# Final feed-forward stage: PSUM bank assignment for transposes and token spreads, PE issue order, and the range of pipeline steps

A Trainium2 kernel in raw Bass, reviewed for correctness before it was run.

## The reference

~~~python
import numpy as np
import jax
import jax.numpy as jnp
def _softmax(x, axis=-1):
    return jax.nn.softmax(x, axis=axis)
def _gelu(x):
    return jax.nn.gelu(x, approximate=True)
def _silu(x):
    return jax.nn.silu(x)
def _sigmoid(x):
    return jax.nn.sigmoid(x)
def _layernorm(x, axis=-1, eps=1e-05):
    m = jnp.mean(x, axis=axis, keepdims=True)
    v = jnp.var(x, axis=axis, keepdims=True)
    return (x - m) / jnp.sqrt(v + eps)
def _scatter_add(tgt, idx, src, axis=0):
    return tgt.at[idx].add(src)
def _segment_sum(src, seg, n):
    return jax.ops.segment_sum(src, seg, n)
kernel_name = 'mk_xattn_ffn_d2_seqx_r8_e1b8ba'
def setup_inputs(seed: int=0):
    np.random.seed(seed)
    _w = jnp.asarray
    def _rec_inputs():
        import jax
        import jax.numpy as jnp
        _rk = jax.random.key(seed)
        x = 7.22e-05 + 1 * jax.random.normal(jax.random.fold_in(_rk, 1), (8, 128, 128), jnp.float32)
        _lenS = 128 - jax.random.randint(jax.random.fold_in(_rk, 7), (8,), 0, max(1, 128 // 4) + 1, jnp.int32)
        _lenS2 = 120 - jax.random.randint(jax.random.fold_in(_rk, 8), (8,), 0, max(1, 120 // 4) + 1, jnp.int32)
        _ctx_1024P = jax.random.normal(jax.random.fold_in(_rk, 11), (8, 16, 128), jnp.float32)
        _ctx_1024c = jax.random.dirichlet(jax.random.fold_in(_rk, 511), 0.3 * jnp.ones((16,), jnp.float32), (8, 120))
        _ctx_1024t = jnp.einsum('bsk,bkd->bsd', _ctx_1024c, _ctx_1024P)
        _ctx_1024t = _ctx_1024t * jax.lax.rsqrt(jnp.mean(jnp.square(_ctx_1024t)) + 1e-12) * 0.953939
        ctx_1024 = 4.13588e-05 + 0.999923 * (_ctx_1024t + 0.3 * jax.random.normal(jax.random.fold_in(_rk, 611), (8, 120, 128), jnp.float32))
        return (x, ctx_1024)
    x, ctx_1024 = _rec_inputs()
    def _L0_xattn_setup():
        import jax, jax.numpy as jnp
        import numpy as np
        EMBED_DIM = 128
        NUM_HEADS = 16
        HEAD_DIM = EMBED_DIM // NUM_HEADS
        B, L = (4, 256)
        NEG_INF = jnp.float32(-1e+30)
        def _split_heads(x):
            b, l, _ = x.shape
            return x.reshape(b, l, NUM_HEADS, HEAD_DIM).transpose(0, 2, 1, 3)
        key = jax.random.key(seed)
        ks = jax.random.split(key, 11)
        s = 1.0 / np.sqrt(EMBED_DIM)
        d = {'query': jax.random.normal(ks[0], (B, L, EMBED_DIM), jnp.float32), 'key': jax.random.normal(ks[1], (B, L, EMBED_DIM), jnp.float32), 'value': jax.random.normal(ks[2], (B, L, EMBED_DIM), jnp.float32), 'Wq': jax.random.uniform(ks[3], (EMBED_DIM, EMBED_DIM), jnp.float32, -s, s), 'bq': jax.random.uniform(ks[4], (EMBED_DIM,), jnp.float32, -s, s), 'Wk': jax.random.uniform(ks[5], (EMBED_DIM, EMBED_DIM), jnp.float32, -s, s), 'bk': jax.random.uniform(ks[6], (EMBED_DIM,), jnp.float32, -s, s), 'Wv': jax.random.uniform(ks[7], (EMBED_DIM, EMBED_DIM), jnp.float32, -s, s), 'bv': jax.random.uniform(ks[8], (EMBED_DIM,), jnp.float32, -s, s), 'Wo': jax.random.uniform(ks[9], (EMBED_DIM, EMBED_DIM), jnp.float32, -s, s), 'bo': jax.random.uniform(ks[10], (EMBED_DIM,), jnp.float32, -s, s)}
        return d
    _L0_xattn_all = _L0_xattn_setup()
    _L0_xattn_in = {k: v for k, v in _L0_xattn_all.items() if k in ('Wq', 'bq', 'Wk', 'bk', 'Wv', 'bv', 'Wo', 'bo')}
    del _L0_xattn_all
    def _L0_ffn_setup():
        import jax, jax.numpy as jnp
        import numpy as np
        HIDDEN = 128
        INNER = 512
        def _weight_quant(w):
            scale = 1.0 / jnp.clip(jnp.mean(jnp.abs(w)), 1e-05)
            wq = jnp.clip(jnp.round(w * scale), -1.0, 1.0) / scale
            return w + jax.lax.stop_gradient(wq - w)
        def _act_quant(x):
            scale = 127.0 / jnp.clip(jnp.max(jnp.abs(x), axis=-1, keepdims=True), 1e-05)
            xq = jnp.clip(jnp.round(x * scale), -128.0, 127.0) / scale
            return x + jax.lax.stop_gradient(xq - x)
        def _bitlinear(x, w):
            return jnp.einsum('bsi,oi->bso', _act_quant(x), _weight_quant(w))
        key = jax.random.key(seed)
        k0, k1, k2, k3 = jax.random.split(key, 4)
        x = jax.random.normal(k0, (4, 256, HIDDEN), dtype=jnp.float32)
        w_gate = jax.random.normal(k1, (INNER, HIDDEN), dtype=jnp.float32) / np.sqrt(HIDDEN)
        w_up = jax.random.normal(k2, (INNER, HIDDEN), dtype=jnp.float32) / np.sqrt(HIDDEN)
        w_down = jax.random.normal(k3, (HIDDEN, INNER), dtype=jnp.float32) / np.sqrt(INNER)
        return {'x': x, 'w_gate': w_gate, 'w_up': w_up, 'w_down': w_down}
    _L0_ffn_all = _L0_ffn_setup()
    _L0_ffn_in = {k: v for k, v in _L0_ffn_all.items() if k in ('w_gate', 'w_up', 'w_down')}
    del _L0_ffn_all
    def _L1_xattn_setup():
        import jax, jax.numpy as jnp
        import numpy as np
        HIDDEN = 128
        NUM_HEADS = 16
        HEAD_DIM = HIDDEN // NUM_HEADS
        SCALE = 1.0 / float(np.sqrt(HEAD_DIM))
        key = jax.random.key(seed)
        ks = jax.random.split(key, 10)
        B, SQ, SKV = (2, 256, 512)
        init = 0.02
        return {'query_states': jax.random.normal(ks[0], (B, SQ, HIDDEN), dtype=jnp.float32), 'key_value_states': jax.random.normal(ks[1], (B, SKV, HIDDEN), dtype=jnp.float32), 'Wq': jax.random.normal(ks[2], (HIDDEN, HIDDEN), dtype=jnp.float32) * init, 'bq': jnp.zeros((HIDDEN,), dtype=jnp.float32), 'Wk': jax.random.normal(ks[3], (HIDDEN, HIDDEN), dtype=jnp.float32) * init, 'bk': jnp.zeros((HIDDEN,), dtype=jnp.float32), 'Wv': jax.random.normal(ks[4], (HIDDEN, HIDDEN), dtype=jnp.float32) * init, 'bv': jnp.zeros((HIDDEN,), dtype=jnp.float32), 'Wo': jax.random.normal(ks[5], (HIDDEN, HIDDEN), dtype=jnp.float32) * init, 'bo': jnp.zeros((HIDDEN,), dtype=jnp.float32)}
    _L1_xattn_all = _L1_xattn_setup()
    _L1_xattn_in = {k: v for k, v in _L1_xattn_all.items() if k in ('Wq', 'bq', 'Wk', 'bk', 'Wv', 'bv', 'Wo', 'bo')}
    del _L1_xattn_all
    def _L1_ffn_setup():
        import jax, jax.numpy as jnp
        import numpy as np
        LORA_DIM = 16
        LORA_TOKEN_INDEX = 1
        B, S, D, H = (4, 256, 128, 512)
        key = jax.random.key(seed)
        ks = jax.random.split(key, 6)
        x = jax.random.normal(ks[0], (B, S, D), dtype=jnp.float32)
        W1 = jax.random.normal(ks[1], (H, D), dtype=jnp.float32) * 0.02
        b1 = jnp.zeros((H,), dtype=jnp.float32)
        W2 = jax.random.normal(ks[2], (D, H), dtype=jnp.float32) * 0.02
        b2 = jnp.zeros((D,), dtype=jnp.float32)
        scale = jnp.asarray(0.001, dtype=jnp.float32)
        return {'x': x, 'W1': W1, 'b1': b1, 'W2': W2, 'b2': b2, 'scale': scale}
    _L1_ffn_all = _L1_ffn_setup()
    _L1_ffn_in = {k: v for k, v in _L1_ffn_all.items() if k in ('W1', 'b1', 'W2', 'b2', 'scale')}
    del _L1_ffn_all
    return {'x': x, 'ctx_1024': ctx_1024, 'L0_xattn_Wq': _L0_xattn_in['Wq'], 'L0_xattn_bq': _L0_xattn_in['bq'], 'L0_xattn_Wk': _L0_xattn_in['Wk'], 'L0_xattn_bk': _L0_xattn_in['bk'], 'L0_xattn_Wv': _L0_xattn_in['Wv'], 'L0_xattn_bv': _L0_xattn_in['bv'], 'L0_xattn_Wo': _L0_xattn_in['Wo'], 'L0_xattn_bo': _L0_xattn_in['bo'], 'L0_ffn_w_gate': _L0_ffn_in['w_gate'], 'L0_ffn_w_up': _L0_ffn_in['w_up'], 'L0_ffn_w_down': _L0_ffn_in['w_down'], 'L1_xattn_Wq': _L1_xattn_in['Wq'], 'L1_xattn_bq': _L1_xattn_in['bq'], 'L1_xattn_Wk': _L1_xattn_in['Wk'], 'L1_xattn_bk': _L1_xattn_in['bk'], 'L1_xattn_Wv': _L1_xattn_in['Wv'], 'L1_xattn_bv': _L1_xattn_in['bv'], 'L1_xattn_Wo': _L1_xattn_in['Wo'], 'L1_xattn_bo': _L1_xattn_in['bo'], 'L1_ffn_W1': _L1_ffn_in['W1'], 'L1_ffn_b1': _L1_ffn_in['b1'], 'L1_ffn_W2': _L1_ffn_in['W2'], 'L1_ffn_b2': _L1_ffn_in['b2'], 'L1_ffn_scale': _L1_ffn_in['scale']}
def reference(x, ctx_1024, L0_xattn_Wq, L0_xattn_bq, L0_xattn_Wk, L0_xattn_bk, L0_xattn_Wv, L0_xattn_bv, L0_xattn_Wo, L0_xattn_bo, L0_ffn_w_gate, L0_ffn_w_up, L0_ffn_w_down, L1_xattn_Wq, L1_xattn_bq, L1_xattn_Wk, L1_xattn_bk, L1_xattn_Wv, L1_xattn_bv, L1_xattn_Wo, L1_xattn_bo, L1_ffn_W1, L1_ffn_b1, L1_ffn_W2, L1_ffn_b2, L1_ffn_scale):
    import jax
    import jax.numpy as jnp
    def _L0_xattn_ref(query, key, value, Wq, bq, Wk, bk, Wv, bv, Wo, bo):
        import jax, jax.numpy as jnp
        import numpy as np
        EMBED_DIM = 128
        NUM_HEADS = 16
        HEAD_DIM = EMBED_DIM // NUM_HEADS
        B, L = (4, 256)
        NEG_INF = jnp.float32(-1e+30)
        def _split_heads(x):
            b, l, _ = x.shape
            return x.reshape(b, l, NUM_HEADS, HEAD_DIM).transpose(0, 2, 1, 3)
        q = _split_heads(query @ Wq.T + bq)
        k = _split_heads(key @ Wk.T + bk)
        v = _split_heads(value @ Wv.T + bv)
        scores = jnp.einsum('bhqd,bhkd->bhqk', q, k) / np.sqrt(HEAD_DIM)
        q_len, k_len = (query.shape[1], key.shape[1])
        causal = jnp.triu(jnp.ones((q_len, k_len), jnp.bool_), k=1)
        scores = jnp.where(causal[None, None], NEG_INF, scores)
        attn = jax.nn.softmax(scores, axis=-1)
        out = jnp.einsum('bhqk,bhkd->bhqd', attn, v)
        out = out.transpose(0, 2, 1, 3).reshape(query.shape[0], q_len, EMBED_DIM)
        return out @ Wo.T + bo
    def _L0_ffn_ref(x, w_gate, w_up, w_down):
        import jax, jax.numpy as jnp
        import numpy as np
        HIDDEN = 128
        INNER = 512
        def _weight_quant(w):
            scale = 1.0 / jnp.clip(jnp.mean(jnp.abs(w)), 1e-05)
            wq = jnp.clip(jnp.round(w * scale), -1.0, 1.0) / scale
            return w + jax.lax.stop_gradient(wq - w)
        def _act_quant(x):
            scale = 127.0 / jnp.clip(jnp.max(jnp.abs(x), axis=-1, keepdims=True), 1e-05)
            xq = jnp.clip(jnp.round(x * scale), -128.0, 127.0) / scale
            return x + jax.lax.stop_gradient(xq - x)
        def _bitlinear(x, w):
            return jnp.einsum('bsi,oi->bso', _act_quant(x), _weight_quant(w))
        gate = jax.nn.silu(_bitlinear(x, w_gate))
        up = _bitlinear(x, w_up)
        return _bitlinear(gate * up, w_down)
    def _L1_xattn_ref(query_states, key_value_states, Wq, bq, Wk, bk, Wv, bv, Wo, bo):
        import jax, jax.numpy as jnp
        import numpy as np
        HIDDEN = 128
        NUM_HEADS = 16
        HEAD_DIM = HIDDEN // NUM_HEADS
        SCALE = 1.0 / float(np.sqrt(HEAD_DIM))
        B, SQ, _ = query_states.shape
        _, SKV, _ = key_value_states.shape
        q = query_states @ Wq.T + bq
        k = key_value_states @ Wk.T + bk
        v = key_value_states @ Wv.T + bv
        q = q.reshape(B, SQ, NUM_HEADS, HEAD_DIM).transpose(0, 2, 1, 3) * SCALE
        k = k.reshape(B, SKV, NUM_HEADS, HEAD_DIM).transpose(0, 2, 1, 3)
        v = v.reshape(B, SKV, NUM_HEADS, HEAD_DIM).transpose(0, 2, 1, 3)
        scores = jnp.einsum('bhqd,bhkd->bhqk', q, k)
        attn = jax.nn.softmax(scores, axis=-1)
        ctx = jnp.einsum('bhqk,bhkd->bhqd', attn, v)
        ctx = ctx.transpose(0, 2, 1, 3).reshape(B, SQ, HIDDEN)
        return ctx @ Wo.T + bo
    def _L1_ffn_ref(x, W1, b1, W2, b2, scale):
        import jax, jax.numpy as jnp
        import numpy as np
        LORA_DIM = 16
        LORA_TOKEN_INDEX = 1
        B, S, D, H = (4, 256, 128, 512)
        Bx, Sx, Dx = x.shape
        Hx = W1.shape[0]
        lt = jax.lax.dynamic_slice_in_dim(x, LORA_TOKEN_INDEX, LORA_DIM, axis=1)
        even = lt[:, ::2, :]
        odd = lt[:, 1::2, :]
        m1 = (even[:, :4, :, None] * odd[:, :4, None, :]).reshape(Bx, Hx, Dx)
        m2 = (even[:, 4:, :, None] * odd[:, 4:, None, :]).reshape(Bx, Dx, Hx)
        h = jnp.einsum('bsd,hd->bsh', x, W1) + scale * jnp.einsum('bsd,bhd->bsh', x, m1) + b1
        h = jax.nn.gelu(h, approximate=False)
        out = jnp.einsum('bsh,oh->bso', h, W2) + scale * jnp.einsum('bsh,boh->bso', h, m2) + b2
        return out
    x = x + _L0_xattn_ref(_layernorm(x, axis=-1), ctx_1024, ctx_1024, L0_xattn_Wq, L0_xattn_bq, L0_xattn_Wk, L0_xattn_bk, L0_xattn_Wv, L0_xattn_bv, L0_xattn_Wo, L0_xattn_bo)
    x = x + _L0_ffn_ref(_layernorm(x, axis=-1), L0_ffn_w_gate, L0_ffn_w_up, L0_ffn_w_down)
    x = x + _L1_xattn_ref(_layernorm(x, axis=-1), ctx_1024, L1_xattn_Wq, L1_xattn_bq, L1_xattn_Wk, L1_xattn_bk, L1_xattn_Wv, L1_xattn_bv, L1_xattn_Wo, L1_xattn_bo)
    x = x + _L1_ffn_ref(_layernorm(x, axis=-1), L1_ffn_W1, L1_ffn_b1, L1_ffn_W2, L1_ffn_b2, L1_ffn_scale)
    return x
_drawn_inputs = setup_inputs
def setup_inputs(seed=0):
    import zlib
    import numpy as np
    out = dict(_drawn_inputs(seed))
    spreads = {'L1_xattn_bq': (0.0, 2.0),
     'L1_xattn_bk': (0.0, 2.0),
     'L1_xattn_bv': (0.0, 0.373),
     'L1_xattn_bo': (0.0, 0.1),
     'L1_ffn_b1': (0.0, 0.348),
     'L1_ffn_b2': (0.0, 0.1)}
    factors = {'L0_xattn_bq': 24.888, 'L0_xattn_bk': 64.0, 'L1_xattn_Wq': 8.0, 'L1_xattn_Wk': 8.0}
    for name, (base, spread) in spreads.items():
        noise = np.random.default_rng([zlib.crc32(name.encode()), seed]).standard_normal(out[name].shape)
        drawn = base * np.exp(spread * noise) if base else spread * noise
        out[name] = jnp.asarray(drawn.astype(out[name].dtype))
    for name, factor in factors.items():
        out[name] = (out[name] * factor).astype(out[name].dtype)
    return out
~~~

## The kernel before

This version passed the check below.

Parts that the change does not touch are left out, as marked.

~~~python
from contextlib import ExitStack
import numpy as np
import concourse.bass as bass
from concourse import mybir
ALU = mybir.AluOpType
ACT = mybir.ActivationFunctionType
AX = mybir.AxisListType
F32 = mybir.dt.float32
F16 = mybir.dt.float16
BF16 = mybir.dt.bfloat16
B, S, D = 8, 128, 128
KK = 120
H, HD = 16, 8
L = 2
R = 32
G = H * R // 128
PER = H // G
LG = L * G
VW = HD + 1
INNER = 512
NC = INNER // 128
SCALE = 1.0 / float(np.sqrt(HD))
EPS = 1e-5
ROUND = 1.5 * 2.0 ** 23
TINY = 1e-5
QMAX = 127.0
ODD, EVEN = 2, 1
QR = 3
PR = 4
NP = 8
PAIR_ROWS = 32
W_KV, W_Q, W_O = 0, 512, 768
BI_KV, BI_Q, BI_O, BI_2, BI_S = 0, 512, 768, 1024, 1152
BI_N = 1153
ONCE = ("project_kv turn_k copy_ks hi_k split_k bias_kv stats_ffn gate_h hidden norm_ffn x_max x_step x_inverse x_scales x_round "
        "h_max h_step h_inverse h_scale h_round down_residual scale_h copy_xqt tanh copy_hqt rstd_ffn turn_xq gate_up turn_hq down").split()
SINGLE = "weight_means weight_scales clip_weights scale_weights weight_sums".split()
ORDER = {"pool": [["clear_shift", 3], ["split_q", 3], ["split_k", 4], ["rstd", 4], ["rstd_ffn", -1], ["add_bias", 0]], "act": [["copy_ov", -1], ["exp", 0, 0], ["exp", 0, 1], ["copy_xnt", 3], ["scale_h", -3], ["copy_qsa", 2], ["exp", 0, 2], ["hi_q", 3], ["copy_ks", 3], ["copy_ot", -1], ["copy_xqt", -2], ["exp", 0, 3], ["hi_k", 4], ["tanh", -2], ["copy_hqt", -3], ["scale_weights", 2]], "dve": [["clip_weights", 1], ["copy_qsb", 0], ["norm_ffn", -2], ["row_max", 1, 0], ["norm", 3], ["x_max", -2], ["down_residual", -4], ["row_max", 1, 1], ["x_step", -2], ["h_max", -3], ["x_inverse", -2], ["h_step", -3], ["divide", -1], ["h_inverse", -3], ["x_scales", -2], ["x_round", -2], ["h_scale", -3], ["row_max", 1, 2], ["scale_q", 3], ["h_round", -3], ["row_max", 1, 3], ["shift", 1], ["weight_means", 3], ["weight_scales", 2], ["bias_kv", 4], ["residual", -1], ["stats", 4], ["stats_ffn", -1], ["gate_h", -2], ["hidden", -2]], "pe": [["pass_a", 1, 0], ["pass_a", 1, 1], ["pass_b", 0, 0], ["pass_b", 0, 1], ["turn_ov", -1], ["turn_xn", 3], ["values", 0, 0], ["pass_a", 1, 2], ["turn_qa", 2], ["pass_b", 0, 2], ["project_q", 3], ["values", 0, 1], ["pass_a", 1, 3], ["turn_o", -1], ["pass_b", 0, 3], ["turn_k", 3], ["project_kv", 4], ["turn_xq", -2], ["values", 0, 2], ["project_o", -1], ["gate_up", -2], ["turn_qb", 1], ["values", 0, 3], ["turn_hq", -3], ["down", -3], ["weight_sums", 3]]}
def build(nc, x_in, ctx_t, w_att, w_ffn0, w_ffn1, bias_row, b1_col, id32, id16, idbf, mask_a, mask_b, out):
    with ExitStack() as ctx:
        def sb(name, shape, dt=F32):
            return ctx.enter_context(nc.sbuf_tensor(name, shape, dt))
        def ps(name, shape, dt=F32):
            return ctx.enter_context(nc.psum_tensor(name, shape, dt))
        def sem(name):
            return ctx.enter_context(nc.semaphore(name))
# ... lines 47 to 52 left out
        bias = sb("bias", [128, BI_N])
        b1c = sb("b1c", [128, NC])
        i32 = sb("i32", [128, 128])
        i16 = sb("i16", [128, 128], F16)
        ibf = sb("ibf", [128, 128], BF16)
# ... lines 58 to 71 left out
        rs = sb("rs", [128, 2])
        xn = sb("xn", [128, 2, D])
        xnt = sb("xnt", [128, 2, 128])
        qf = sb("qf", [128, 2, D])
        qx = sb("qx", [128, QR, H, R], F16)
# ... lines 77 to 106 left out
        hq = sb("hq", [128, 2, INNER], BF16)
        hqt = sb("hqt", [128, 2, NC, 128], BF16)
        xh = sb("xh", [PAIR_ROWS, 2, D], F16)
        xl = sb("xl", [PAIR_ROWS, 2, D], F16)
        osc = sb("osc", [128, 2, NP])
        w1e = sb("w1e", [128, 2, INNER])
        w2e = sb("w2e", [128, 2, NC, D])
        ht = sb("ht", [128, 2, NC, 128])
        psA = ps("psA", [128, 2, 512])
        psB = ps("psB", [128, 2, 512])
        psO = ps("psO", [128, 512])
        psT = ps("psT", [128, 512], F16)
        psK = ps("psK", [128, 512])
        psX = ps("psX", [128, 128])
        d_x0, d_x1, d_ctx0, d_ctx1, d_wkv, d_wqo, d_bias, d_id, d_mask = (sem(n) for n in (
            "d_x0", "d_x1", "d_ctx0", "d_ctx1", "d_wkv", "d_wqo", "d_bias", "d_id", "d_mask"))
# ... lines 123 to 125 left out
            "s_init", "s_kzero0", "s_kzero1", "s_bqs", "s_ozero"))
        s_kv, s_kf, s_khi, s_kx, s_vx, s_kt, s_ks = (sem(n) for n in (
            "s_kv", "s_kf", "s_khi", "s_kx", "s_vx", "s_kt", "s_ks"))
        s_st, s_mv, s_ve, s_rs, s_xn = (sem(n) for n in ("s_st", "s_mv", "s_ve", "s_rs", "s_xn"))
        s_tx, s_xnt, s_q, s_qf, s_qz, s_qhi, s_qx = (sem(n) for n in (
            "s_tx", "s_xnt", "s_q", "s_qf", "s_qz", "s_qhi", "s_qx"))
        s_qta, s_qsa, s_a, s_max, s_mhi, s_shift = (sem(n) for n in (
            "s_qta", "s_qsa", "s_a", "s_max", "s_mhi", "s_shift"))
        s_qtb, s_qsb, s_b, s_exp, s_pv, s_ov, s_tov = (sem(n) for n in (
            "s_qtb", "s_qsb", "s_b", "s_exp", "s_pv", "s_ov", "s_tov"))
        s_rec, s_on, s_to, s_ot, s_yo, s_xb = (sem(n) for n in ("s_rec", "s_on", "s_to", "s_ot", "s_yo", "s_xb"))
        s_x1, s_x2, s_x3, s_x4 = (sem(n) for n in ("s_x1", "s_x2", "s_x3", "s_x4"))
        s_ws, s_wt, s_wm, s_wr, s_wc, s_wq = (sem(n) for n in ("s_ws", "s_wt", "s_wm", "s_wr", "s_wc", "s_wq"))
        s_fst, s_fmv, s_fve, s_frs = (sem(n) for n in ("s_fst", "s_fmv", "s_fve", "s_frs"))
        s_xr, s_xmax, s_xa, s_xinv, s_xsc, s_xs2, s_xr2, s_xq, s_tq, s_xqt = (sem(n) for n in (
            "s_xr", "s_xmax", "s_xa", "s_xinv", "s_xsc", "s_xs2", "s_xr2", "s_xq", "s_tq", "s_xqt"))
        s_g, s_u, s_th, s_gate, s_h, s_hmax, s_ha, s_hinv, s_hsc = (sem(n) for n in (
            "s_g", "s_u", "s_th", "s_gate", "s_h", "s_hmax", "s_ha", "s_hinv", "s_hsc"))
        s_hr, s_hq, s_thq, s_hqt, s_yd = (sem(n) for n in ("s_hr", "s_hq", "s_thq", "s_hqt", "s_yd"))
        s_xh, s_xl, s_eb, s_osc, s_w1e, s_w2e, s_hp, s_ht, s_y1 = (sem(n) for n in (
            "s_xh", "s_xl", "s_eb", "s_osc", "s_w1e", "s_w2e", "s_hp", "s_ht", "s_y1"))
        STEPS = range(-4, L * B + 2)
        def at(step, j, *args, n=L * B):
            if 0 <= j < n:
                step(j, *args)
        block = ctx.enter_context(nc.Block())
        @block.sync
        def _(sp):
            xv = x_in.rearrange("b s d -> s b d")
            sp.dma_start(x[:, 0:2, :], xv[:, 0:2, :]).then_inc(d_x0, 16)
            sp.dma_start(ctxt[:, 0:2 * KK], ctx_t[:, 0:2 * KK]).then_inc(d_ctx0, 16)
            sp.dma_start(watt[:, W_KV:W_Q], w_att[:, W_KV:W_Q]).then_inc(d_wkv, 16)
            sp.dma_start(watt[:, W_Q:1024], w_att[:, W_Q:1024]).then_inc(d_wqo, 16)
            sp.dma_start(ctxt[:, 2 * KK:B * KK], ctx_t[:, 2 * KK:B * KK]).then_inc(d_ctx1, 16)
            sp.dma_start(x[:, 2:B, :], xv[:, 2:B, :]).then_inc(d_x1, 16)
            sp.dma_start(wf0[:, :, :], w_ffn0.rearrange("p (a n) -> p a n", a=3)).then_inc(d_wf0, 16)
            sp.dma_start(wf1[:, :, :], w_ffn1.rearrange("p (a n) -> p a n", a=2)).then_inc(d_wf1, 16)
            sp.dma_start(b1c[:, :], b1_col).then_inc(d_b1, 16)
            for b in range(B):
                if b < B // 2:
                    sp.wait_ge(s_kzero0, b + 1)
                else:
                    sp.wait_ge(s_kzero1, b - B // 2 + 1)
                sp.wait_ge(s_ks, b + 1)
# ... lines 170 to 177 left out
        def _(pool):
# ... lines 179 to 206 left out
            def add_bias(k):
                b = k % B
                if k < B:
                    pool.wait_ge(d_x0 if b < 2 else d_x1, 16)
                    pool.wait_ge(d_bias, 16)
                else:
                    pool.wait_ge(s_x2 if k < 2 * B else s_x3, b + 1)
                col = (BI_O, BI_O + D, BI_2)[k // B]
                pool.tensor_tensor(xb[:, b, :], x[:, b, :], bias[:, col:col + D], ALU.add).then_inc(s_xb, 1)
# ... lines 216 to 224 left out
            fns = locals()
            for t in STEPS:
                for fn, off, *a in ORDER["pool"]:
                    at(fns[fn], t + off, *a, n=B if fn in ONCE else 1 if fn in SINGLE else L * B)
            for b in range(B):
                k = 2 * B + b
                rstd(k)
                pool.wait_ge(s_xn, k + 1)
                if b >= 2:
                    pool.wait_ge(s_eb, b - 1)
                pool.tensor_copy(xh[:, b % 2, :], xn[0:PAIR_ROWS, k % 2, :]).then_inc(s_xh, 1)
                pool.wait_ge(s_xh, b + 1)
                pool.tensor_tensor(xl[:, b % 2, :], xn[0:PAIR_ROWS, k % 2, :], xh[:, b % 2, :],
                                   ALU.subtract).then_inc(s_xl, 1)
                add_bias(k)
        @block.scalar
        def _(act):
            act.dma_start(bias[:, :], bias_row.to_broadcast([128, BI_N])).then_inc(d_bias, 16)
            act.dma_start(i32[:, :], id32).then_inc(d_id, 16)
            act.dma_start(i16[:, :], id16).then_inc(d_id, 16)
            act.dma_start(ibf[:, :], idbf).then_inc(d_id, 16)
            act.dma_start(maska[:, :], mask_a).then_inc(d_mask, 16)
            act.dma_start(maskb[:, :], mask_b).then_inc(d_mask, 16)
            def scale_weights(_):
                act.wait_ge(s_wr, 1)
                act.wait_ge(s_init, 7)
                for w in range(3):
                    act.activation(wtmp[:, w, :], wf0[:, w, :], ACT.Identity, bias=magic[:, :],
                                   scale=wrec[:, w:w + 1]).then_inc(s_wt, 1)
            def copy_xnt(k):
                act.wait_ge(s_tx, k + 1)
                if k >= 2:
                    act.wait_ge(s_q, min(k - 1, L * B))
                if k >= 2 * B + 2:
                    act.wait_ge(s_hp, k - 2 * B - 1)
                    act.wait_ge(s_osc, k - 2 * B - 1)
                act.copy(xnt[:, k % 2, :], psX[:, :]).then_inc(s_xnt, 1)
            def hi_k(b):
                act.wait_ge(s_kf, b + 1)
                act.wait_ge(s_init, 7)
                if b >= 2:
                    act.wait_ge(s_kt, b - 1)
                k = kf[:, b % 2, :].rearrange("p (h d) -> p h d", d=HD)
                parts = kx[:, b % 2, :, :].rearrange("p h (c d) -> p h c d", d=HD)
                act.copy(parts[:, :, 0:3:2, :], k.unsqueeze(2).to_broadcast([KK, L * H, 2, HD])).then_inc(s_khi, 1)
            def copy_ks(b):
                act.wait_ge(s_kt, b + 1)
                if b >= 2:
                    act.wait_ge(d_kbd[b % 2], 64 * (b // 2))
                act.copy(ks[:, b % 2, :], psK[:, :].bitcast(F16)[:, 0:LG * KK]).then_inc(s_ks, 1)
            def hi_q(j):
                act.wait_ge(s_qf, j + 1)
                act.wait_ge(s_init, 7)
                if j >= QR:
                    act.wait_ge(s_qtb, j - QR + 1)
                q = qf[:, j % 2, :].rearrange("p (h d) -> p h d", d=HD)
                parts = qx[:, j % QR, :, :].rearrange("p h (c d) -> p h c d", d=HD)
                act.copy(parts[:, :, 0:2, :], q.unsqueeze(2).to_broadcast([128, H, 2, HD])).then_inc(s_qhi, 1)
            def copy_qsa(j):
                act.wait_ge(s_qta, j + 1)
                act.copy(qsa[:, j % 2, :, :], psT[:, :].rearrange("p (g s) -> p g s", g=G)).then_inc(s_qsa, 1)
            def exp(j, g):
                u = G * j + g
# ... lines 288 to 291 left out
            def copy_ov(j):
                act.wait_ge(s_pv, G * (j + 1))
                if j >= 2:
                    act.wait_ge(s_tov, j - 1)
                act.copy(ov[:, j % 2, :, :], psO[:, :].rearrange("p (g s) -> p g s", g=G)).then_inc(s_ov, 1)
            def copy_ot(j):
                act.wait_ge(s_to, j + 1)
                if j >= 2:
                    act.wait_ge(s_yo, j - 1)
                act.copy(ot[:, j % 2, :], psX[:, :]).then_inc(s_ot, 1)
            def copy_xqt(b):
                act.wait_ge(s_tq, b + 1)
                if b >= 2:
                    act.wait_ge(s_u, b - 1)
                act.copy(xqt[:, b % 2, :], psT[:, 0:128].bitcast(BF16)).then_inc(s_xqt, 1)
            def tanh(b):
                act.wait_ge(s_g, b + 1)
                act.wait_ge(s_xsc, b + 1)
                if b >= 2:
                    act.wait_ge(s_gate, b - 1)
                act.activation(th[:, b % 2, :], psA[:, 0, :], ACT.Tanh, scale=xsc[:, b % 2, 0:1]).then_inc(s_th, 1)
            def scale_h(b):
                act.wait_ge(s_hinv, b + 1)
# ... lines 315 to 318 left out
            def copy_hqt(b):
                act.wait_ge(s_thq, b + 1)
                if b >= 2:
                    act.wait_ge(s_yd, b - 1)
                act.copy(hqt[:, b % 2, :, :],
                         psT[:, :].bitcast(BF16).rearrange("p (c s) -> p c s", c=NC)).then_inc(s_hqt, 1)
            fns = locals()
            for t in STEPS:
                for fn, off, *a in ORDER["act"]:
                    at(fns[fn], t + off, *a, n=B if fn in ONCE else 1 if fn in SINGLE else L * B)
            def gelu(b):
                act.wait_ge(s_hp, b + 1)
                if b == 0:
                    act.wait_ge(d_b1, 16)
                if b >= 2:
                    act.wait_ge(s_y1, b - 1)
                for c in range(NC):
                    act.activation(ht[:, b % 2, c, :], psB[:, b % 2, c * 128:(c + 1) * 128], ACT.Gelu,
                                   bias=b1c[:, c:c + 1]).then_inc(s_ht, 1)
# ... lines 338 to 343 left out
        def _(dve):
            dve.memset(psO[:, :], 0.0).then_inc(s_ozero, 1)
            for b in range(B // 2):
                dve.memset(kbd[:, b, :, :].rearrange("p i n -> p (i n)").bitcast(F32), 0.0).then_inc(s_kzero0, 1)
            def stats(k):
                b = k % B
                if k < B:
                    dve.wait_ge(d_x0 if b < 2 else d_x1, 16)
                else:
                    dve.wait_ge(s_x2 if k < 2 * B else s_x3, b + 1)
                dve.bn_stats(st[:, k % 2, :], x[:, b, :]).then_inc(s_st, 1)
                dve.wait_ge(s_st, k + 1)
# ... lines 356 to 361 left out
            def norm(k):
                b = k % B
                dve.wait_ge(s_rs, k + 1)
                if k >= 2:
                    dve.wait_ge(s_tx, k - 1)
                if k >= 2 * B + 2:
                    dve.wait_ge(s_xl, k - 2 * B - 1)
                dve.tensor_scalar(xn[:, k % 2, :], x[:, b, :], mv[:, k % 2, 0:1], rs[:, k % 2:k % 2 + 1],
                                  ALU.subtract, ALU.mult).then_inc(s_xn, 1)
            def bias_kv(b):
# ... lines 372 to 374 left out
                if b >= 2:
                    dve.wait_ge(s_kx, b - 1)
                dve.tensor_tensor(kf[:, b % 2, :], psK[0:KK, 0:256], bias[0:KK, BI_KV:BI_KV + 256],
                                  ALU.add).then_inc(s_kf, 1)
                if b == 0:
                    dve.wait_ge(s_init, 7)
                dve.tensor_tensor(vx[:, b, :, 0:HD], psK[0:KK, 256:512].rearrange("p (h d) -> p h d", d=HD),
                                  bias[0:KK, BI_KV + 256:BI_KV + 512].rearrange("p (h d) -> p h d", d=HD),
                                  ALU.add).then_inc(s_vx, 1)
# ... lines 384 to 395 left out
            def row_max(j, g):
                u = G * j + g
                dve.wait_ge(s_a, u + 1)
                dve.tensor_reduce(mx[:, j % 2, PER * g:PER * (g + 1)],
                                  psA[:, u % 2, 0:PER * KK].rearrange("p (i k) -> p i k", i=PER),
                                  AX.X, ALU.max).then_inc(s_max, 1)
            def shift(j):
                dve.wait_ge(s_max, G * (j + 1))
# ... lines 404 to 408 left out
            def copy_qsb(j):
                dve.wait_ge(s_qtb, j + 1)
                dve.tensor_copy(qsb[:, j % 2, :, :],
                                psT[:, :].rearrange("p (g s) -> p g s", g=G)).then_inc(s_qsb, 1)
            def divide(j):
                o = psK[:, :].rearrange("p (h v) -> p h v", v=R)
                dve.wait_ge(s_tov, j + 1)
                dve.reciprocal(rec[:, j % 2, :], o[:, :, HD]).then_inc(s_rec, 1)
# ... lines 417 to 422 left out
            def residual(k):
# ... lines 424 to 426 left out
                dve.wait_ge(s_xb, k + 1)
                dve.tensor_tensor(x[:, b, :], psX[:, :], xb[:, b, :], ALU.add).then_inc(done, 1)
            def weight_means(_):
                dve.wait_ge(d_wf0, 16)
                dve.tensor_reduce(wsum[:, :], wf0[:, :, :], AX.X, ALU.add,
                                  apply_absolute_value=True).then_inc(s_ws, 1)
            def weight_scales(_):
                dve.wait_ge(s_wm, 1)
                dve.tensor_scalar(wmc[:, :], psK[:, 0:3], 1.0 / (INNER * D), TINY,
                                  ALU.mult, ALU.max).then_inc(s_ws, 1)
                dve.wait_ge(s_ws, 2)
                dve.tensor_scalar(whalf[:, 0:1], wmc[:, 0:1], 0.5, None, ALU.mult).then_inc(s_ws, 1)
                dve.tensor_copy(whalf[:, 1:3], wmc[:, 1:3]).then_inc(s_ws, 1)
                dve.reciprocal(wrec[:, :], wmc[:, :]).then_inc(s_wr, 1)
            def clip_weights(_):
                dve.wait_ge(s_wt, 3)
                dve.tensor_scalar(wtmp2[:, :, :], wtmp[:, :, :], ROUND, 1.0, ALU.subtract, ALU.min).then_inc(s_wc, 1)
                dve.wait_ge(s_wc, 1)
                dve.tensor_scalar(wq[:, :, :], wtmp2[:, :, :], -1.0, None, ALU.max).then_inc(s_wq, 1)
            def norm_ffn(b):
                r = b % 2
# ... lines 448 to 450 left out
            def x_max(b):
                dve.wait_ge(s_xr, b + 1)
                dve.tensor_reduce(xa[:, b % 2, 0:1], xr[:, b % 2, :], AX.X, ALU.max,
                                  apply_absolute_value=True).then_inc(s_xmax, 1)
            def x_step(b):
                dve.wait_ge(s_xmax, b + 1)
                dve.tensor_scalar(xa[:, b % 2, 1:2], xa[:, b % 2, 0:1], TINY, 1.0 / QMAX,
                                  ALU.max, ALU.mult).then_inc(s_xa, 1)
            def x_inverse(b):
                dve.wait_ge(s_xa, b + 1)
# ... lines 461 to 466 left out
            def x_round(b):
# ... lines 468 to 473 left out
                if b >= 2:
                    dve.wait_ge(s_tq, b - 1)
                dve.tensor_scalar(xq[:, r, :], xr2[:, r, :], ROUND, QMAX, ALU.subtract, ALU.min).then_inc(s_xq, 1)
            def gate_h(b):
                dve.wait_ge(s_th, b + 1)
                dve.scalar_tensor_tensor(out=gate[:, b % 2, :], in0=th[:, b % 2, :], scalar=1.0,
                                         in1=psA[:, 0, :], op0=ALU.add, op1=ALU.mult).then_inc(s_gate, 1)
            def hidden(b):
                r = b % 2
# ... lines 483 to 485 left out
                if b >= 2:
                    dve.wait_ge(s_hr, b - 1)
                dve.scalar_tensor_tensor(out=hid[:, r, :], in0=psA[:, 1, :], scalar=xsc[:, r, 2:3],
                                         in1=gate[:, r, :], op0=ALU.mult, op1=ALU.mult).then_inc(s_h, 1)
            def h_max(b):
                dve.wait_ge(s_h, b + 1)
                dve.tensor_reduce(ha[:, b % 2, 0:1], hid[:, b % 2, :], AX.X, ALU.max,
                                  apply_absolute_value=True).then_inc(s_hmax, 1)
            def h_step(b):
                dve.wait_ge(s_hmax, b + 1)
                dve.tensor_scalar(ha[:, b % 2, 1:2], ha[:, b % 2, 0:1], TINY, 1.0 / QMAX,
                                  ALU.max, ALU.mult).then_inc(s_ha, 1)
            def h_inverse(b):
                dve.wait_ge(s_ha, b + 1)
# ... lines 500 to 503 left out
            def h_round(b):
                r = b % 2
                dve.wait_ge(s_hr, b + 1)
                if b >= 2:
                    dve.wait_ge(s_thq, b - 1)
                dve.tensor_scalar(hq[:, r, :], hr[:, r, :], ROUND, QMAX, ALU.subtract, ALU.min).then_inc(s_hq, 1)
            def down_residual(b):
                dve.wait_ge(s_yd, b + 1)
                dve.wait_ge(s_hsc, b + 1)
                dve.scalar_tensor_tensor(out=x[:, b, :], in0=psX[:, :], scalar=ha[:, b % 2, 3:4],
                                         in1=x[:, b, :], op0=ALU.mult, op1=ALU.add).then_inc(s_x2, 1)
            fns = locals()
            for t in STEPS:
                for fn, off, *a in ORDER["dve"]:
                    at(fns[fn], t + off, *a, n=B if fn in ONCE else 1 if fn in SINGLE else L * B)
            def odd_scales(b):
                k = 2 * B + b
                dve.wait_ge(s_xnt, k + 1)
                dve.tensor_scalar(osc[:, b % 2, :], xnt[:, k % 2, ODD:ODD + 2 * NP:2], bias[:, BI_S:BI_S + 1],
                                  None, ALU.mult).then_inc(s_osc, 1)
            def weights(b):
                r = b % 2
                dve.wait_ge(s_osc, b + 1)
                dve.wait_ge(s_eb, b + 1)
                if b == 0:
                    dve.wait_ge(d_wf1, 16)
                if b >= 2:
                    dve.wait_ge(s_y1, b - 1)
                for i in range(NC):
                    c = slice(i * 128, (i + 1) * 128)
                    dve.scalar_tensor_tensor(out=w1e[:, r, c], in0=psA[:, 0, c], scalar=osc[:, r, i:i + 1],
                                             in1=wf1[:, 0, c], op0=ALU.mult, op1=ALU.add).then_inc(s_w1e, 1)
                for i in range(NC):
                    o = slice(i * 32, (i + 1) * 32)
                    dve.scalar_tensor_tensor(
                        out=w2e[:, r, :, o],
                        in0=psA[:, 1, i * 128:(i + 1) * 128].rearrange("p (q r) -> p r q", r=NC),
                        scalar=osc[:, r, NC + i:NC + i + 1],
                        in1=wf1[:, 1, :].rearrange("p (r o) -> p r o", r=NC)[:, :, o],
                        op0=ALU.mult, op1=ALU.add).then_inc(s_w2e, 1)
            stats(2 * B)
            norm(2 * B)
            stats(2 * B + 1)
            for b in range(B):
                if b + 1 < B:
                    norm(2 * B + b + 1)
                odd_scales(b)
                weights(b)
                if b + 2 < B:
                    stats(2 * B + b + 2)
                if b >= 1:
                    residual(2 * B + b - 1)
            residual(3 * B - 1)
        @block.tensor
        def _(pe):
            read = {"psA0": None, "psA1": None, "psO": (s_ozero, 1), "psT": None, "psK": None, "psX": None}
            def take(bank, reader, count):
                if read[bank]:
                    pe.wait_ge(*read[bank])
                read[bank] = (reader, count)
            def project_kv(b):
                if b == 0:
                    pe.wait_ge(d_ctx0, 16)
                    pe.wait_ge(d_wkv, 16)
                if b == 2:
                    pe.wait_ge(d_ctx1, 16)
                take("psK", s_vx, b + 1)
                pe.matmul(psK[0:KK, :], ctxt[:, b * KK:(b + 1) * KK], watt[:, W_KV:W_KV + 512],
                          start=True, stop=True).then_inc(s_kv, 1)
            def turn_k(b):
                pe.wait_ge(s_kx, b + 1)
                if b == 0:
                    pe.wait_ge(d_id, 48)
                take("psK", s_ks, b + 1)
                for lg in range(LG):
                    mm = pe.transpose(psK[:, :].bitcast(F16)[:, lg * KK:(lg + 1) * KK],
                                      kx[:, b % 2, PER * lg:PER * (lg + 1), :].rearrange("p h r -> p (h r)"),
                                      i16[0:KK, 0:KK])
                mm.then_inc(s_kt, 1)
            def turn_xn(k):
                pe.wait_ge(s_xn, k + 1)
                if k == 0:
                    pe.wait_ge(d_id, 48)
                take("psX", s_xnt, k + 1)
                pe.transpose(psX[:, :], xn[:, k % 2, :], i32[:, :]).then_inc(s_tx, 1)
            def project_q(j):
                if j == 0:
                    pe.wait_ge(d_wqo, 16)
                pe.wait_ge(s_xnt, j + 1)
                take("psX", s_qf, j + 1)
                c = W_Q + (j // B) * D
                pe.matmul(psX[:, :], xnt[:, j % 2, :], watt[:, c:c + D], start=True, stop=True).then_inc(s_q, 1)
            def turn_q(j, reader, signal):
                take("psT", reader, j + 1)
                for g in range(G):
                    mm = pe.transpose(psT[:, g * 128:(g + 1) * 128],
                                      qx[:, j % QR, PER * g:PER * (g + 1), :].rearrange("p h r -> p (h r)"),
                                      i16[:, :])
                mm.then_inc(signal, 1)
            def turn_qa(j):
                pe.wait_ge(s_qx, j + 1)
                pe.wait_ge(s_qz, j + 1)
                turn_q(j, s_qsa, s_qta)
            def turn_qb(j):
                pe.wait_ge(s_shift, j + 1)
                turn_q(j, s_qsb, s_qtb)
            def pass_a(j, g):
                ly, b, u = j // B, j % B, G * j + g
                lg = ly * G + g
                if g == 0:
                    pe.wait_ge(s_qsa, j + 1)
                    pe.wait_ge(d_kbd[b % 2], 64 * (b // 2 + 1))
                    if j == 0:
                        pe.wait_ge(d_mask, 32)
                take(f"psA{u % 2}", s_max, u + 1)
                if ly == 0:
                    pe.matmul(psA[:, u % 2, 0:PER * KK], ibf[:, :],
                              maska[:, :].unsqueeze(1).to_broadcast([128, PER, KK]), start=True, stop=False)
                pe.matmul(psA[:, u % 2, 0:PER * KK], qsa[:, j % 2, g, :], kbd[:, b, :, lg * KK:(lg + 1) * KK],
                          start=ly == 1, stop=True).then_inc(s_a, 1)
            def pass_b(j, g):
# ... lines 625 to 638 left out
                mm.then_inc(s_b, 1)
            def values(j, g):
                ly, b, u = j // B, j % B, G * j + g
                pe.wait_ge(s_exp, u + 1)
                if g == 0:
                    if ly == 0:
                        pe.wait_ge(s_vx, b + 1)
                        pe.wait_ge(s_init, 7)
                    take("psO", s_ov, j + 1)
                for i in range(PER):
                    mm = pe.matmul(psO[R * i:R * i + VW, g * 128:(g + 1) * 128],
                                   vx[:, b, ly * H + PER * g + i, :], pt[:, u % PR, i * 128:(i + 1) * 128],
                                   start=True, stop=True)
                mm.then_inc(s_pv, 1)
            def turn_ov(j):
                pe.wait_ge(s_ov, j + 1)
                take("psK", s_on, j + 1)
                for g in range(G):
                    mm = pe.transpose(psK[:, g * 128:(g + 1) * 128], ov[:, j % 2, g, :], i32[:, :])
                mm.then_inc(s_tov, 1)
            def turn_o(j):
                pe.wait_ge(s_on, j + 1)
                take("psX", s_ot, j + 1)
                pe.transpose(psX[:, :], on[:, j % 2, :], i32[:, :]).then_inc(s_to, 1)
            def project_o(j):
                pe.wait_ge(s_ot, j + 1)
                take("psX", s_x3 if j >= B else s_x1, j % B + 1)
                c = W_O + (j // B) * D
                pe.matmul(psX[:, :], ot[:, j % 2, :], watt[:, c:c + D], start=True, stop=True).then_inc(s_yo, 1)
            def weight_sums(_):
                pe.wait_ge(s_ws, 1)
                pe.wait_ge(s_init, 7)
                take("psK", s_ws, 2)
                pe.matmul(psK[:, 0:3], ones[:, :], wsum[:, :], start=True, stop=True).then_inc(s_wm, 1)
            def turn_xq(b):
                pe.wait_ge(s_xq, b + 1)
                take("psT", s_xqt, b + 1)
                pe.transpose(psT[:, 0:128].bitcast(BF16), xq[:, b % 2, :], ibf[:, :]).then_inc(s_tq, 1)
            def gate_up(b):
                pe.wait_ge(s_xqt, b + 1)
                if b == 0:
                    pe.wait_ge(s_wq, 1)
                take("psA0", s_gate, b + 1)
                pe.matmul(psA[:, 0, :], xqt[:, b % 2, :], wq[:, 0, :], start=True, stop=True).then_inc(s_g, 1)
                take("psA1", s_h, b + 1)
                pe.matmul(psA[:, 1, :], xqt[:, b % 2, :], wq[:, 1, :], start=True, stop=True).then_inc(s_u, 1)
            def turn_hq(b):
                pe.wait_ge(s_hq, b + 1)
                take("psT", s_hqt, b + 1)
                for c in range(NC):
                    mm = pe.transpose(psT[:, c * 128:(c + 1) * 128].bitcast(BF16),
                                      hq[:, b % 2, c * 128:(c + 1) * 128], ibf[:, :])
                mm.then_inc(s_thq, 1)
            def down(b):
                pe.wait_ge(s_hqt, b + 1)
                take("psX", s_x2, b + 1)
                for c in range(NC):
                    mm = pe.matmul(psX[:, :], hqt[:, b % 2, c, :], wq[:, 2, c * 128:(c + 1) * 128],
                                   start=c == 0, stop=c == NC - 1)
                mm.then_inc(s_yd, 1)
            fns = locals()
            for t in STEPS:
                for fn, off, *a in ORDER["pe"]:
                    at(fns[fn], t + off, *a, n=B if fn in ONCE else 1 if fn in SINGLE else L * B)
            def spread_even(b):
                pe.wait_ge(s_xl, b + 1)
                take("psA0", s_w1e, NC * (b + 1))
                take("psA1", s_w2e, NC * (b + 1))
                for i in range(NP):
                    tok = EVEN + 2 * i
                    pick = i16[0:PAIR_ROWS, tok:tok + 1].to_broadcast([PAIR_ROWS, 128])
                    o = psA[:, i // NC, (i % NC) * 128:(i % NC + 1) * 128]
                    pe.matmul(o, pick, xh[:, b % 2, :], start=True, stop=False)
                    mm = pe.matmul(o, pick, xl[:, b % 2, :], start=False, stop=True)
                mm.then_inc(s_eb, 1)
            def inner(b):
                k = 2 * B + b
                pe.wait_ge(s_xnt, k + 1)
                pe.wait_ge(s_w1e, NC * (b + 1))
                if b >= 2:
                    pe.wait_ge(s_ht, NC * (b - 1))
                for c in range(NC):
                    mm = pe.matmul(psB[:, b % 2, c * 128:(c + 1) * 128], w1e[:, b % 2, c * 128:(c + 1) * 128],
                                   xnt[:, k % 2, :], start=True, stop=True)
                mm.then_inc(s_hp, 1)
            def outer(b):
                pe.wait_ge(s_w2e, NC * (b + 1))
                take("psX", s_x4, b + 1)
                for c in range(NC):
                    pe.wait_ge(s_ht, NC * b + c + 1)
                    mm = pe.matmul(psX[:, :], ht[:, b % 2, c, :], w2e[:, b % 2, c, :],
                                   start=c == 0, stop=c == NC - 1)
                mm.then_inc(s_y1, 1)
            turn_xn(2 * B)
            spread_even(0)
            for b in range(B):
                inner(b)
                if b + 1 < B:
                    turn_xn(2 * B + b + 1)
                    spread_even(b + 1)
                outer(b)
def kernel(**inputs):
    import numpy as _np
    import ml_dtypes as _ml
    import concourse.bacc as _bacc
    from concourse import mybir as _mybir
    from concourse.bass_utils import run_bass_kernel_spmd as _run
    a = {k: _np.asarray(v) for k, v in inputs.items()}
    def chunks(w):
        return w.reshape(NC, 128, D).transpose(1, 0, 2).reshape(128, NC * D)
    rows = _np.arange(S)[:, None]
    keys = _np.arange(KK)[None, :]
    mask = _np.where(keys > rows, -1e30, 0.0).astype(_ml.bfloat16)
    eye = _np.eye(128, dtype=_np.float32)
    data = {
        "x_in": a["x"],
        "ctx_t": a["ctx_1024"].transpose(2, 0, 1).reshape(D, B * KK),
        "w_att": _np.concatenate([a[f"L{l}_xattn_{n}"].T for n, l in (
            ("Wk", 0), ("Wk", 1), ("Wv", 0), ("Wv", 1), ("Wq", 0), ("Wq", 1), ("Wo", 0), ("Wo", 1))], axis=1),
        "w_ffn0": _np.concatenate([a["L0_ffn_w_gate"].T, a["L0_ffn_w_up"].T, chunks(a["L0_ffn_w_down"].T)], axis=1),
        "w_ffn1": _np.concatenate([a["L1_ffn_W1"].T, chunks(a["L1_ffn_W2"].T)], axis=1),
        "bias_row": _np.concatenate([a[f"L{l}_xattn_{n}"] for n, l in (
            ("bk", 0), ("bk", 1), ("bv", 0), ("bv", 1), ("bq", 0), ("bq", 1), ("bo", 0), ("bo", 1))]
            + [a["L1_ffn_b2"], a["L1_ffn_scale"].reshape(1)])[None, :],
        "b1_col": a["L1_ffn_b1"].reshape(NC, 128).T,
        "id32": eye,
        "id16": eye.astype(_np.float16),
# ... lines 766 to 771 left out
    for name, v in data.items():
        v = _np.ascontiguousarray(v)
        arrays[name] = v
        args.append(nc.dram_tensor(name, v.shape, _mybir.dt.from_np(v.dtype), kind="ExternalInput").ap())
    args.append(nc.dram_tensor("out", (B, S, D), _mybir.dt.float32, kind="ExternalOutput").ap())
# ... lines 777 to 780 left out
~~~

## The change

The last feed-forward stage shares psX between its input transpose and its output product, and one pair of psA banks between every batch's token spread, so the batches run nearly in series. The change moves the late transposes to the idle psT bank and alternates the spreads between psA and the idle psO/psK pair. PE can then issue the next batch's transpose and spread before the current batch's `inner`. The step range is now derived from the offsets in `ORDER` instead of being written by hand.

~~~diff
--- before.py
+++ after.py
@@ -143,9 +143,10 @@
             "s_g", "s_u", "s_th", "s_gate", "s_h", "s_hmax", "s_ha", "s_hinv", "s_hsc"))
         s_hr, s_hq, s_thq, s_hqt, s_yd = (sem(n) for n in ("s_hr", "s_hq", "s_thq", "s_hqt", "s_yd"))
         s_xh, s_xl, s_eb, s_osc, s_w1e, s_w2e, s_hp, s_ht, s_y1 = (sem(n) for n in (
             "s_xh", "s_xl", "s_eb", "s_osc", "s_w1e", "s_w2e", "s_hp", "s_ht", "s_y1"))
-        STEPS = range(-4, L * B + 2)
+        OFF = [x[1] for l in ORDER.values() for x in l]
+        STEPS = range(-max(OFF), L * B - min(OFF))
         def at(step, j, *args, n=L * B):
             if 0 <= j < n:
                 step(j, *args)
         block = ctx.enter_context(nc.Block())
@@ -257,9 +258,9 @@
                     act.wait_ge(s_q, min(k - 1, L * B))
                 if k >= 2 * B + 2:
                     act.wait_ge(s_hp, k - 2 * B - 1)
                     act.wait_ge(s_osc, k - 2 * B - 1)
-                act.copy(xnt[:, k % 2, :], psX[:, :]).then_inc(s_xnt, 1)
+                act.copy(xnt[:, k % 2, :], psX[:, :] if k < 2 * B else psT[:, 0:256].bitcast(F32)).then_inc(s_xnt, 1)
             def hi_k(b):
                 act.wait_ge(s_kf, b + 1)
                 act.wait_ge(s_init, 7)
                 if b >= 2:
@@ -522,23 +523,24 @@
                 dve.tensor_scalar(osc[:, b % 2, :], xnt[:, k % 2, ODD:ODD + 2 * NP:2], bias[:, BI_S:BI_S + 1],
                                   None, ALU.mult).then_inc(s_osc, 1)
             def weights(b):
                 r = b % 2
+                e1, e2 = (psA[:, 0, :], psA[:, 1, :]) if r == 0 else (psO[:, :], psK[:, :])
                 dve.wait_ge(s_osc, b + 1)
                 dve.wait_ge(s_eb, b + 1)
                 if b == 0:
                     dve.wait_ge(d_wf1, 16)
                 if b >= 2:
                     dve.wait_ge(s_y1, b - 1)
                 for i in range(NC):
                     c = slice(i * 128, (i + 1) * 128)
-                    dve.scalar_tensor_tensor(out=w1e[:, r, c], in0=psA[:, 0, c], scalar=osc[:, r, i:i + 1],
+                    dve.scalar_tensor_tensor(out=w1e[:, r, c], in0=e1[:, c], scalar=osc[:, r, i:i + 1],
                                              in1=wf1[:, 0, c], op0=ALU.mult, op1=ALU.add).then_inc(s_w1e, 1)
                 for i in range(NC):
                     o = slice(i * 32, (i + 1) * 32)
                     dve.scalar_tensor_tensor(
                         out=w2e[:, r, :, o],
-                        in0=psA[:, 1, i * 128:(i + 1) * 128].rearrange("p (q r) -> p r q", r=NC),
+                        in0=e2[:, i * 128:(i + 1) * 128].rearrange("p (q r) -> p r q", r=NC),
                         scalar=osc[:, r, NC + i:NC + i + 1],
                         in1=wf1[:, 1, :].rearrange("p (r o) -> p r o", r=NC)[:, :, o],
                         op0=ALU.mult, op1=ALU.add).then_inc(s_w2e, 1)
             stats(2 * B)
@@ -583,10 +585,11 @@
             def turn_xn(k):
                 pe.wait_ge(s_xn, k + 1)
                 if k == 0:
                     pe.wait_ge(d_id, 48)
-                take("psX", s_xnt, k + 1)
-                pe.transpose(psX[:, :], xn[:, k % 2, :], i32[:, :]).then_inc(s_tx, 1)
+                take("psX" if k < 2 * B else "psT", s_xnt, k + 1)
+                pe.transpose(psX[:, :] if k < 2 * B else psT[:, 0:256].bitcast(F32), xn[:, k % 2, :],
+                             i32[:, :]).then_inc(s_tx, 1)
             def project_q(j):
                 if j == 0:
                     pe.wait_ge(d_wqo, 16)
                 pe.wait_ge(s_xnt, j + 1)
@@ -701,14 +704,15 @@
                 for fn, off, *a in ORDER["pe"]:
                     at(fns[fn], t + off, *a, n=B if fn in ONCE else 1 if fn in SINGLE else L * B)
             def spread_even(b):
                 pe.wait_ge(s_xl, b + 1)
-                take("psA0", s_w1e, NC * (b + 1))
-                take("psA1", s_w2e, NC * (b + 1))
+                banks = (("psA0", psA[:, 0, :]), ("psA1", psA[:, 1, :])) if b % 2 == 0 else (("psO", psO), ("psK", psK))
+                take(banks[0][0], s_w1e, NC * (b + 1))
+                take(banks[1][0], s_w2e, NC * (b + 1))
                 for i in range(NP):
                     tok = EVEN + 2 * i
                     pick = i16[0:PAIR_ROWS, tok:tok + 1].to_broadcast([PAIR_ROWS, 128])
-                    o = psA[:, i // NC, (i % NC) * 128:(i % NC + 1) * 128]
+                    o = banks[i // NC][1][:, (i % NC) * 128:(i % NC + 1) * 128]
                     pe.matmul(o, pick, xh[:, b % 2, :], start=True, stop=False)
                     mm = pe.matmul(o, pick, xl[:, b % 2, :], start=False, stop=True)
                 mm.then_inc(s_eb, 1)
             def inner(b):
@@ -731,12 +735,12 @@
                 mm.then_inc(s_y1, 1)
             turn_xn(2 * B)
             spread_even(0)
             for b in range(B):
-                inner(b)
                 if b + 1 < B:
                     turn_xn(2 * B + b + 1)
                     spread_even(b + 1)
+                inner(b)
                 outer(b)
 def kernel(**inputs):
     import numpy as _np
     import ml_dtypes as _ml
~~~

## The check

The check is the build for the chip, then a run in the instruction-level simulator with its race detector on. The run must end, and the outputs must be finite and agree with the reference within bounds. The ways it can end:

A. it passes
B. a data race: two accesses to the same memory (SBUF, PSUM or DRAM) that nothing orders, a PSUM bank conflict among them
C. a semaphore race: a wait that different increments can meet, or an increment or clear that is not ordered with a wait and can change what the wait sees
D. deadlock or hang: instructions wait on each other for ever, whether the build finds the cycle, the simulator stops, or the run times out
E. NaN or inf turns up in an output or on the way
F. wrong values: finite, but they differ from the reference by more than the check allows
G. a read of memory that was never written or still holds another tile's data, or an access out of bounds
H. the build refuses the kernel: no space, an operand or instruction that the hardware rules do not allow, or a check of the builder such as low-precision accumulation
I. the chip stops the program with an error

## The review, before the run

Riskiest first: banks that change owner, then the new PE order.

**psT, late transposes.** The last main-loop user is `turn_qb(15)`, which leaves `read["psT"] = (s_qsb, 16)`. `turn_xn(16)` waits for that, so `copy_qsb(15)` has finished. Each later `turn_xn(k)` waits for `s_xnt >= k`, which is `copy_xnt(k-1)`. ACT reads after `s_tx >= k+1`. Writer and reader switch on the same test, `k < 2 * B`, with the same view `psT[:, 0:256].bitcast(F32)`. That view is 256 fp16 = 128 fp32, inside the 1 KiB tensor. Input and output of the transpose are both fp32. Widening a sliced view has a precedent in the `kbd` memset.

**psX.** It now carries only `outer` in this stage. `outer(0)` waits for `(s_x3, 8)` left by `project_o(15)`. `outer(b)` waits for `s_x4 >= b`, which is `residual(2B+b-1)`.

**psO and psK, odd spreads.** `spread_even(1)` waits for `(s_ov, 16)` and `(s_on, 16)`, the counts left by `values(15, 0)` and `turn_ov(15)`. `copy_ov(15)` and `divide(15)` are therefore done. `weights` picks psO for `e1` and psK for `e2` when `r == 1`. The takes pair psO with `s_w1e` and psK with `s_w2e`, in the same order. `spread_even(3)` waits for 8 on each, exactly two calls of four increments. The even pair waits for 4 before `spread_even(2)`.

**Accumulation.** Each 128-column group is a start matmul followed at once by its closing matmul. No group is open when the next start clears the bank's written bits, which follows the Trainium skill's PSUM page. Eight groups fill 2 x 512 columns on all 128 partitions, so `weights` reads nothing unwritten in psO or psK.

**Deadlock from the new order.** At trip b, PE needs:
- `norm(2B+b+1)`. DVE reaches it after `weights(b-1)` and `residual(2B+b-2)`, which need `spread_even(b-1)` and `outer(b-2)`. Both were issued at trip b-2 (at b = 1, `spread_even(0)` precedes the loop and there is no such residual).
- Pool's `xl(b+1)`, which needs `s_eb >= b`, that is `spread_even(b-1)`.
- `inner(b)` needs `weights(b)`, whose spread was issued one trip earlier.
- `outer(b)` needs `residual(2B+b-1)`, which DVE issues after `weights(b)` and which waits only for `outer(b-1)`.

The ACT tail is not shown. `copy_xnt(2B+b+1)` before or after `gelu(b)` both work. Apart from its own transpose, `turn_xn(2B+b+1)`, that copy needs at most `inner(b-1)` by its own waits, or `inner(b)` if it sits behind `gelu(b)`. The next transpose that depends on it is at PE trip b+1, after `inner(b)`.

**Two-slot SBUF buffers under the look-ahead.**
- `xnt`: `copy_xnt(2B+b+2)` waits for `s_hp >= b+1` and `s_osc >= b+1`, so both readers of the slot are done.
- `xn`: `norm` waits for `s_tx` and `s_xl`, unchanged.
- `xh`, `xl`: Pool waits for `s_eb >= b-1`.
- `w1e`, `w2e`: `s_y1 >= b-1`.
- `psB`: `s_ht`; the first use follows the `s_exp` waits in `values`.

**Semaphores.** Each semaphore touched has one producing engine and only rises. `s_eb` running one ahead is harmless to the `>=` waits.

**STEPS.** The offsets run from -4 to 4, so the range is -4..19 instead of -4..17. The lowest offset of a step with 16 trips is -1, so its last trip is t = 16. `down_residual` at -4 ends at t = 11. The two extra steps emit nothing. The comprehension's `x` has its own scope and does not replace the tensor `x`.

**Indices and numerics.** `psA[:, 0, :]` drops the middle dimension, so `e1[:, c]` and the `"p (q r) -> p r q"` view keep their old shapes. The arithmetic is the same.

The least trusted place is the crossing from the main loop into psO, psK and psT, because those waits rest on the last recorded taker of each bank. The counts 16, 16 and 16 hold.

Chances: A 0.92, B 0.03, C 0.005, D 0.02, E 0.003, F 0.01, G 0.005, H 0.005, I 0.002.

Forecast: A.

## The result

The version passed the check.

## Which parts matter

Each of these was run through the same check:

- the change without its part at lines 147 to 147 (from `STEPS = range(-4, L * B + 2)`) of the kernel before: passed the check
- the change without its part at lines 587 to 588 (from `take("psX", s_xnt, k + 1)`) of the kernel before: gave wrong values ("output 0 (8, 128, 128): relative error 3.398e+18 (under 2e-2 is asked for); farthest at (3, 49, 56): -3.3967270771097915e+20 for 1.2499891519546509")

## Why

The change moves work to other PSUM banks and lets PE run one batch ahead. It holds because each moved writer has a matching reader, and because the last main-loop reads of psT, psO and psK are done before those banks change use, which the waits in `take` ensure.

**Transpose and its copy.** `turn_xn` and `copy_xnt` both switch on `k < 2 * B` and both use `psT[:, 0:256].bitcast(F32)`. One run settles that they must move together. With the `turn_xn` part left out, the transpose still goes to psX while ACT copies from psT, and the check reports wrong values with a relative error of 3.398e+18. By the code, psT then still holds the fp16 output of `turn_qb(15)`, which is read as fp32. Those bytes had been written, and `s_tx` still counted up, so nothing stopped the run. A semaphore only says that a transpose finished; it does not say into which bank.

**Entry into each bank.** The last main-loop takers are `turn_qb` for psT, `values` for psO and `turn_ov` for psK, each at j = 15.
- The recorded waits are therefore `(s_qsb, 16)`, `(s_ov, 16)` and `(s_on, 16)`.
- `turn_xn(16)` and `spread_even(1)` wait on them through `take`.
- PE has by then also waited for `s_ov` in `turn_ov(15)` and for `s_on` in `turn_o(15)`, so for psO and psK these waits repeat earlier ones. Between late transposes the wait on psT is needed: without it `turn_xn(17)` could overwrite psT while `copy_xnt(16)` reads it (not run).

**Alternating spreads.** `spread_even` picks by `b % 2 == 0` and `weights` by `r == 0`, with `r = b % 2`. psO pairs with `s_w1e` and psK with `s_w2e`. The take for b = 1 records `NC * 2` = 8. The take for b = 3 waits for those eight, which is `weights(0)` and `weights(1)` complete. Had `weights` kept psA for odd batches, it would have read another batch's data or raced with it (not run).

**PE order.** `spread_even(b + 1)` now stands before `inner(b)`.
- DVE's `weights(b)` needs `spread_even(b)`, which PE issued in the trip before, or ahead of the loop for b = 0.
- `norm(2 * B + b + 1)` precedes `weights(b)` in DVE order. What stands before it there needs from PE only work of earlier trips or from ahead of the loop.
- `xl(b + 1)` on Pool needs at most `s_eb` = b, which is `spread_even(b - 1)`.

No wait in the code shown points to something later on PE. The left-out run also ended, with the new order in place and the late transpose still taking psX, so that order does not hang without the move to psT either.

**Two-slot buffers.** `copy_xnt` waits for `s_hp` and `s_osc`, which cover both readers of the old `xnt` slot. `weights` waits for `s_y1 >= b - 1` before it writes `w1e` and `w2e` again. These waits were there before and are still enough with PE one batch ahead.

**Step range.** The offsets run from -4 to 4, so the range becomes -4 to 19 instead of -4 to 17. The last 16-trip step has offset -1 and ends at t = 16, so the added steps emit nothing. The run with the old range passed, which fits: this part is neutral.

The evidence does not separate the alternating banks from the new order, since neither was left out alone. It also shows no times, so whether the change is faster is open. The end of the ACT block is left out above, so its order rests on the passing run.

## On a chip

No run on a chip is shown, so agreement there and any gain in speed are open. By the Trainium skill's PSUM page, two engines on one bank and quadrant at once end in an error on the chip. The code guards the moved banks with increments attached to the engine instructions themselves, which that page requires.

## The review in hindsight

The forecast was right. The deciding step was to find the last main-loop taker of psT, psO and psK and work out the waits it leaves, 16 on each, and then to check that writer and reader of every moved bank switch on the same test. The left-out run later showed that this pairing carries the result. The review's trace of the new PE order against DVE, Pool and both possible ACT orders closed the deadlock question, and its count for `STEPS` agrees with the run on the old range. One small slip: `residual` waits for Pool's `s_xb` as well, not only for `outer(b-1)`. That add follows `xl(b-1)` on Pool, so the conclusion stands.

## What to carry to other kernels

When a value moves to another PSUM bank, check that the writer, the reader and the recorded wait all move under the same condition. A semaphore that counts completions still counts when the data went elsewhere, and a reader of old but written bytes can give finite wrong values without a race or a hang. For a widened step range, work out the last step that emits anything before expecting an effect.
